# Router pipeline rescheduled between GpSimd and the Vector engine, with the second half's gate work moved to its own semaphore

A Trainium2 kernel in raw Bass, reviewed for correctness before it was run.

## The reference

~~~python
import numpy as np
import jax
import jax.numpy as jnp
def _softmax(x, axis=-1):
    return jax.nn.softmax(x, axis=axis)
def _gelu(x):
    return jax.nn.gelu(x, approximate=True)
def _silu(x):
    return jax.nn.silu(x)
def _sigmoid(x):
    return jax.nn.sigmoid(x)
def _layernorm(x, axis=-1, eps=1e-05):
    m = jnp.mean(x, axis=axis, keepdims=True)
    v = jnp.var(x, axis=axis, keepdims=True)
    return (x - m) / jnp.sqrt(v + eps)
def _scatter_add(tgt, idx, src, axis=0):
    return tgt.at[idx].add(src)
def _segment_sum(src, seg, n):
    return jax.ops.segment_sum(src, seg, n)
kernel_name = 'mk_metaformer_d1_conv_nchw128_r2_260359'
def setup_inputs(seed: int=0):
    np.random.seed(seed)
    _w = jnp.asarray
    def _rec_inputs():
        import jax
        import jax.numpy as jnp
        _gk = jax.random.key(seed)
        x = -0.0001636 + 1 * jax.random.normal(jax.random.fold_in(_gk, 1), (16, 64, 112, 112), jnp.float32)
        return x
    x = _rec_inputs()
    def _L0_conv_setup():
        import jax, jax.numpy as jnp
        import numpy as np
        key = jax.random.key(seed)
        k1, k2, k3 = jax.random.split(key, 3)
        B, C, H, W = (16, 64, 112, 112)
        x = jax.random.normal(k1, (B, C, H, W), dtype=jnp.float32)
        fan_in = 2 * 3 * 3
        bound = 1.0 / np.sqrt(fan_in)
        conv_w = jax.random.uniform(k2, (1, 2, 3, 3), jnp.float32, -bound, bound)
        conv_b = jax.random.uniform(k3, (1,), jnp.float32, -bound, bound)
        return {'x': x, 'conv_w': conv_w, 'conv_b': conv_b}
    _L0_conv_all = _L0_conv_setup()
    _L0_conv_in = {k: v for k, v in _L0_conv_all.items() if k in ('conv_w', 'conv_b')}
    del _L0_conv_all
    def _L0_ffn_setup():
        import jax, jax.numpy as jnp
        import numpy as np
        B, N, D, C, E, K = (8, 4096, 64, 64, 8, 2)
        key = jax.random.key(seed)
        k0, k1, k2 = jax.random.split(key, 3)
        x = jax.random.normal(k0, (B, N, D), dtype=jnp.float32)
        router_w = jax.random.normal(k1, (D, E), dtype=jnp.float32) * 0.05
        router_b = jnp.zeros((E,), dtype=jnp.float32)
        expert_w = jax.random.normal(k2, (E, D, C), dtype=jnp.float32) * (1.0 / np.sqrt(D))
        expert_b = jnp.zeros((E, C), dtype=jnp.float32)
        return {'x': x, 'router_w': router_w, 'router_b': router_b, 'expert_w': expert_w, 'expert_b': expert_b}
    _L0_ffn_all = _L0_ffn_setup()
    _L0_ffn_in = {k: v for k, v in _L0_ffn_all.items() if k in ('router_w', 'router_b', 'expert_w', 'expert_b')}
    del _L0_ffn_all
    return {'x': x, 'L0_conv_conv_w': _L0_conv_in['conv_w'], 'L0_conv_conv_b': _L0_conv_in['conv_b'], 'L0_ffn_router_w': _L0_ffn_in['router_w'], 'L0_ffn_router_b': _L0_ffn_in['router_b'], 'L0_ffn_expert_w': _L0_ffn_in['expert_w'], 'L0_ffn_expert_b': _L0_ffn_in['expert_b']}
def reference(x, L0_conv_conv_w, L0_conv_conv_b, L0_ffn_router_w, L0_ffn_router_b, L0_ffn_expert_w, L0_ffn_expert_b):
    import jax
    import jax.numpy as jnp
    def _L0_conv_ref(x, conv_w, conv_b):
        import jax, jax.numpy as jnp
        import numpy as np
        pooled = jnp.stack([jnp.max(x, axis=1), jnp.mean(x, axis=1)], axis=1)
        y = jax.lax.conv_general_dilated(pooled, conv_w, window_strides=(1, 1), padding=((1, 1), (1, 1)), dimension_numbers=('NCHW', 'OIHW', 'NCHW')) + conv_b[None, :, None, None]
        scale = jax.nn.sigmoid(y)
        return x * scale
    def _L0_ffn_ref(x, router_w, router_b, expert_w, expert_b):
        import jax, jax.numpy as jnp
        import numpy as np
        B, N, D, C, E, K = (8, 4096, 64, 64, 8, 2)
        router_probs = jax.nn.softmax(x @ router_w + router_b, axis=-1)
        top_p, top_i = jax.lax.top_k(router_probs, K)
        top_p = top_p / jnp.sum(top_p, axis=-1, keepdims=True)
        expert_out = jnp.einsum('bnd,edc->bnec', x, expert_w) + expert_b
        gathered = jnp.take_along_axis(expert_out, top_i[..., None], axis=2)
        return jnp.einsum('bnk,bnkc->bnc', top_p, gathered)
    def _gn(v, G=32, eps=1e-05):
        B_, C_, H_, W_ = v.shape
        g = v.reshape(B_, G, C_ // G, H_, W_)
        m = jnp.mean(g, axis=(2, 3, 4), keepdims=True)
        s = jnp.var(g, axis=(2, 3, 4), keepdims=True)
        return ((g - m) / jnp.sqrt(s + eps)).reshape(v.shape)
    def _ln_c(v, eps=1e-06):
        m = jnp.mean(v, axis=1, keepdims=True)
        s = jnp.var(v, axis=1, keepdims=True)
        return (v - m) / jnp.sqrt(s + eps)
    def _ln_t(v, eps=1e-05):
        m = jnp.mean(v, axis=-1, keepdims=True)
        s = jnp.var(v, axis=-1, keepdims=True)
        return (v - m) / jnp.sqrt(s + eps)
    def _to_tokens(v):
        B_, C_, H_, W_ = v.shape
        return v.reshape(B_, C_, H_ * W_).transpose(0, 2, 1)
    def _from_tokens(t, like):
        B_, C_, H_, W_ = like.shape
        return t.transpose(0, 2, 1).reshape(B_, C_, H_, W_)
    x = x + _L0_conv_ref(_ln_c(x), L0_conv_conv_w, L0_conv_conv_b)
    t = _to_tokens(x)
    t = t + _L0_ffn_ref(_ln_t(t), L0_ffn_router_w, L0_ffn_router_b, L0_ffn_expert_w, L0_ffn_expert_b)
    x = _from_tokens(t, x)
    return x
_drawn_inputs = setup_inputs
def setup_inputs(seed=0):
    import zlib
    import numpy as np
    out = dict(_drawn_inputs(seed))
    spreads = {'L0_ffn_router_b': (0.0, 0.1), 'L0_ffn_expert_b': (0.0, 0.1)}
    factors = {}
    for name, (base, spread) in spreads.items():
        noise = np.random.default_rng([zlib.crc32(name.encode()), seed]).standard_normal(out[name].shape)
        drawn = base * np.exp(spread * noise) if base else spread * noise
        out[name] = jnp.asarray(drawn.astype(out[name].dtype))
    for name, factor in factors.items():
        out[name] = (out[name] * factor).astype(out[name].dtype)
    return out
~~~

## The kernel before

This version passed the check below.

Parts that the change does not touch are left out, as marked.

~~~python
from contextlib import ExitStack
import numpy as np
import concourse.bass as bass
from concourse import mybir
F32 = mybir.dt.float32
BF16 = mybir.dt.bfloat16
F16 = mybir.dt.float16
ALU = mybir.AluOpType
ACT = mybir.ActivationFunctionType
AX = mybir.AxisListType
B, CH, H, W = 16, 64, 112, 112
E = 8
P = 128
PAIRS = B // 2
ROWS = 8
STEPS = H // ROWS
TOK = ROWS * W
HALF = TOK // 2
GRP = 4
NGRP = ROWS // GRP
KT = E // 2
UNITS = 2 * KT
LN = E + 2
T1N = CH + LN
CC = P + CH + 1
XA = 7
EARLY_LOADS = 4
EARLY = 6
JOIN = 6
QUADS = 4
LAG = 2
QN = 2 * E + 2
SB = 64
QUAD = 32
B_LO = 4
QG, QB_HI, QA, QM = B_LO, B_LO + E, 2 * E, 2 * E + 1
BLOCK, AGAIN = QUAD - QN, QG
D_PAIR = (0, 1, 3, 0, 1, 3)
P_PAIR = 2
ND, NP = 6, 2
D_PLACE = (1, 2, 4, 5, 6, 8)
P_PLACE = (3, 7)
EPS1, EPS2 = 1e-6, 1e-5
BIG = 1e30
ROOT = ("guess", "u_a", "t_a", "q_a", "y_a", "u_b", "w_b")
ROOT_GAIN = 8.0 / 3.0
SQRT_CH = 8.0
R_UNIT = SQRT_CH / ROOT_GAIN
HALF_ROUTER = ("top", "ge", "key", "key_max", "oh1", "dl", "top2", "d", "ge2", "key2", "key_max2", "oh2")
B_LATE = ("ge2_1", "key2_1", "key_max2_1", "oh2_1")
B_DVE = (tuple(n + "1" for n in ROOT) + ("r1", "av", "part_sum", "v2")
         + tuple(n + "2" for n in ROOT) + ("r2", "rho") + tuple(n + "_0" for n in HALF_ROUTER)
         + tuple(n + "_1" for n in HALF_ROUTER if n + "_1" not in B_LATE))
B_POOL = ("lg_0", "bias_0", "lg_1", "bias_1", "m1_0", "m2_0", "qb_0", "qg_0", "m1_1", "m2_1", "qb_1",
          "qg_1")
B_NORM = ("e1", "pool_max", "pool_mean", "am", "e2")
B_ACT = ("sig", "wide_0", "qa_0", "g1_0", "g2_0", "wide2_0", "wide_1", "g1_1", "g2_1", "qa_1", "wide2_1")
GUESS = 0x5F3759DF
def bias_col(e):
    return e if e < B_LO else E + e
def rows_of(b, copy, col):
    base = b * SB + copy * QUAD
    low = col - AGAIN * copy
    return [base + col] + ([base + QN + low] if 0 <= low < BLOCK else [])
def bias_rows(b):
    low = [0 if e < B_LO else 1 for e in range(0, E, B_LO)]
    plain = [rows_of(b, 0, bias_col(e))[0] for e in range(0, E, B_LO)]
    plain += [rows_of(b, c, bias_col(e))[1] for e, c in zip(range(0, E, B_LO), low)]
    return plain, [rows_of(b, 1, bias_col(e))[0] for e in range(0, E, B_LO)]
def constant_arrays():
# ... lines 71 to 99 left out
def gated_expert_program(nc, x, conv_w, conv_b, router_w, router_b, expert_w, expert_b, const_f, const_g, out):
    xv = x.rearrange("(q b) c h w -> q (b c) (h w)", b=2)
    ov = out.rearrange("(q b) c h w -> q (b c) (h w)", b=2)
    with ExitStack() as ctx:
        def sb(name, shape, dt=F32):
            return ctx.enter_context(nc.sbuf_tensor(name, shape, dt))
        def ps(name, shape, dt=F32):
            return ctx.enter_context(nc.psum_tensor(name, shape, dt))
        def sem(name):
            return ctx.enter_context(nc.semaphore(name))
# ... lines 110 to 158 left out
        key_max = sb("key_max", [W, 2 * H], BF16)
        g1 = sb("g1", [W, 2 * H])
        g2 = sb("g2", [W, 2 * H])
        lg = sb("lg", [W, 2 * H, E])
        band_part = lg[:, :, :].rearrange("w n e -> w (n e)")[:, 0:W]
        dl = sb("dl", [W, 2 * H, E])
        key = sb("key", [W, 2 * H, E], BF16)
        oh1 = sb("oh1", [W, 2 * H, E], BF16)
        ge = sb("ge", [W, 2 * H, E], BF16)
        oh2 = sb("oh2", [W, 2 * H, E], BF16)
        q = sb("q", [W, H, 2 * QN])
        parts = sb("parts", [W, 2, ROWS, 2 * SB], F16)
# ... lines 171 to 188 left out
        setup_ones = sem("setup_ones")
        ld_xa = [sem(f"ld_xa{i}") for i in range(XA)]
        ld_xd = [sem(f"ld_xd{i}") for i in range(2)]
        ld_xc = [sem(f"ld_xc{i}") for i in range(2)]
        stored = [sem(f"stored{i}") for i in range(2)]
        centred = sem("centred")
        centred_out = sem("centred_out")
        squared = sem("squared")
        maxed = sem("maxed")
        summed = sem("summed")
        joined = sem("joined")
        b_act = sem("b_act")
        b_dve = sem("b_dve")
        b_late = sem("b_late")
        b_pool = sem("b_pool")
        b_norm = sem("b_norm")
        pool_squared = sem("pool_squared")
        convolved = sem("convolved")
        part1 = sem("part1")
        rest1 = sem("rest1")
        turned = sem("turned")
        s_ready = sem("s_ready")
        spread_d = sem("spread_d")
        spread_p = sem("spread_p")
        gate_out = sem("gate_out")
        scaled_d = sem("scaled_d")
        scaled_p = sem("scaled_p")
        a1_spread = sem("a1_spread")
        a1_out = sem("a1_out")
        scaled_x = sem("scaled_x")
        mixed = sem("mixed")
        final = sem("final")
        FIRST_LOADS, LOADS, BIAS_LOADS = 3 * 16, 5 * 16, 12 * 16
        POOL_SETUP = 5 + 1 + 6 * 5 + 1 + 4
        def at(r, first, per, n):
            return (r - first) * per + n
        def due(count):
            return count > 0
        def a_at(r, per_step, step, n):
            if r >= PAIRS:
                return PAIRS * STEPS * per_step
            return at(r, 0, per_step * STEPS, per_step * step + n)
        def b_at(r, per_round, n):
            return at(r, 1, per_round, n)
        def c_at(r, per_step, v, n):
            return at(r, 2, per_step * STEPS, per_step * v + n)
        def slot_at(r, v, add):
            return at(r, 2, add * STEPS // 2, add * (v // 2 + 1))
        def on(r, v):
            return 0 <= (r - 2) * STEPS + v < PAIRS * STEPS
        JOINS = 2
        b_sem = {B_DVE: b_dve, B_LATE: b_late, B_NORM: b_norm, B_POOL: b_pool, B_ACT: b_act}
        def squared_at(r, step, n):
            if r == 0:
                return step * QUADS // NGRP + min(n, QUADS // NGRP)
            steps = min(r, PAIRS) * STEPS + (step if r < PAIRS else 0)
            return QUADS * steps - STEPS * QUADS // NGRP + (n if r < PAIRS else 0)
        def summed_at(r, step, g):
            if r == 0:
                return NGRP * step + g + 1
            return NGRP * STEPS + step + (step + 1) // 2 + 1 + (1 - step % 2 if g == 1 else 0)
        def b_done(eng, r, ops, name):
            if due(count := b_at(r, len(ops), ops.index(name) + 1)):
                eng.wait_ge(b_sem[ops], count)
        ROOT_END = {1: "t_a1", 2: "y_a1", 3: "r1", 6: "v2", 7: "t_a2", 8: "y_a2", 9: "rho"}
        HALF_END = {12: "top_0", 13: "ge_0", 14: "key_max_0", 15: "oh1_0", 16: "dl_0", 17: "d_0", 18: "ge2_0",
                    19: "key2_0", 20: "key_max2_0", 21: "oh2_0", 22: "top_1", 23: "ge_1", 24: "key_max_1",
                    25: "oh1_1", 26: "dl_1", 27: "d_1"}
        LATE_END = {0: "ge2_1", 4: "key_max2_1", 5: "oh2_1"}
        def vector_place(eng, r, place):
            if r <= PAIRS and place in ROOT_END:
                b_done(eng, r, B_DVE, ROOT_END[place])
            if place in HALF_END and (r == PAIRS and place % 2 == 1 or place == 15) and r <= PAIRS:
                b_done(eng, r, B_DVE, HALF_END[place])
            if PAIRS <= r <= PAIRS + 1 and place in LATE_END:
                b_done(eng, r - 1, B_LATE, LATE_END[place])
        def centre_pairs(r):
            early = [moe, gb[:, 0:2, :], gb[:, 2:4, :], tm]
            return [tm] if r >= 2 else early[0:4 - r]
        def centre_pair(r, step, g):
            pairs = centre_pairs(r)
            pair = pairs[(NGRP * step + g) % len(pairs)]
            return pair[0:W, :, 0:GRP * T1N].rearrange("w b (j n) -> w b j n", j=GRP)
        def read_out(eng, r, step, g):
            if due(count := a_at(r, NGRP, step, g)):
                eng.wait_ge(centred_out, count)
        def logits_at(step):
            return (early_l, step * ROWS) if step < EARLY else (logit_mean, step * ROWS)
        def stats_at(step):
            n = step % STEPS
            return (early_s if n < EARLY else stats), 2 * ROWS * n
        def quadrants(v):
            return parts[:, v % 2, :, :].rearrange("w j (i k) -> w (j i) k", k=QUAD) \
# ... lines 282 to 291 left out
        by_image = "w (h b) -> w b h"
        first, second = slice(0, H), slice(H, 2 * H)
        def wide(t, rows=slice(0, 2 * H)):
            return t[:, rows].unsqueeze(2).to_broadcast([W, rows.stop - rows.start, E])
        prios = prio[:, :].unsqueeze(1).to_broadcast([W, H, E])
        block = ctx.enter_context(nc.Block())
        @block.sync
        def _(sp):
# ... lines 300 to 302 left out
            def load_xd(r, pairs, v):
                if due(count := c_at(r, ND, v - 2, ND)):
                    sp.wait_ge(scaled_d, count)
                pair = pairs[2] if v >= 0 else pairs[3]
                cols = slice((v % STEPS) * TOK, (v % STEPS + 1) * TOK)
                for b in range(2):
# ... lines 309 to 311 left out
            def load_xc(r, pairs, v):
                if due(count := c_at(r, NP, v - 2, NP)):
                    sp.wait_ge(scaled_p, count)
                pair = pairs[2] if v >= 0 else pairs[3]
                src = xv[bass.ds(pair, 1), :, (v % STEPS) * TOK:(v % STEPS + 1) * TOK].rearrange("a p t -> p (a t)")
                sp.dma_start(xc[:, v % 2, :], src).then_inc(ld_xc[v % 2], 16)
# ... lines 318 to 372 left out
        def _(pe):
# ... lines 374 to 417 left out
            def spread_for_dve(r, v, i):
# ... lines 419 to 424 left out
                else:
                    before = {1: 0, 2: 2, 4: 3, 5: 5}[i]
                    if due(count := c_at(r, ND, v, before)):
                        pe.wait_ge(scaled_d, count)
                spread(v, D_PAIR[i], i // 3, 1 if i in (0, 3) else 0).then_inc(spread_d, 1)
            def spread_for_pool(r, v, j):
                if j == 0:
# ... lines 432 to 555 left out
        def _(dve):
# ... lines 557 to 582 left out
            def scale_unit(r, v, i):
# ... lines 584 to 592 left out
                dve.tensor_tensor(gx[:, i, :, :], gb[:, 2 * slot:2 * slot + 2, 0:HALF],
                                  xd[:, v % 2, :, c * HALF:(c + 1) * HALF], ALU.mult).then_inc(scaled_d, 1)
            def finish(r, v, c):
                sl = v % 2
# ... lines 597 to 603 left out
                cols = slice(c * HALF, (c + 1) * HALF)
                dve.tensor_tensor(ot[:, sl, cols], moe[:, c, 0:HALF], tt[:, sl, cols], ALU.add).then_inc(final, 1)
            def own(r, name):
                b_done(dve, r, B_DVE, name)
            def largest(to, of, rows):
                return dve.tensor_reduce(to[:, rows], of[:, rows, :], AX.X, ALU.max)
            def at_top(of, t, rows):
                return dve.tensor_tensor(ge[:, rows, :], of[:, rows, :], wide(t, rows), ALU.is_ge)
            def tie_key(r, h, rows):
                own(r, f"ge_{h}")
                dve.tensor_tensor(key[:, rows, :], ge[:, rows, :], prios, ALU.mult).then_inc(b_dve, 1)
            def first_of_ties(r, h, rows):
                own(r, f"key_{h}")
                largest(key_max, key, rows).then_inc(b_dve, 1)
            def second_tie_key(r, h, rows, group):
                b_done(dve, r, group, f"ge2_{h}")
                dve.tensor_tensor(key[:, rows, :], ge[:, rows, :], prios, ALU.mult).then_inc(b_sem[group], 1)
            def second_of_ties(r, h, rows, group):
                b_done(dve, r, group, f"key2_{h}")
                largest(key_max, key, rows).then_inc(b_sem[group], 1)
            def first_expert(r, h, rows):
                b_done(dve, r, B_ACT, f"wide_{h}")
                dve.tensor_tensor(oh1[:, rows, :], prios, ge[:, rows, :], ALU.is_equal).then_inc(b_dve, 1)
            def logits_left(r, h, rows):
                own(r, f"oh1_{h}")
                dve.scalar_tensor_tensor(out=dl[:, rows, :], in0=oh1[:, rows, :], scalar=-BIG, in1=lg[:, rows, :],
                                         op0=ALU.mult, op1=ALU.add).then_inc(b_dve, 1)
            def second_logit(r, h, rows):
                own(r, f"dl_{h}")
                largest(top2, dl, rows).then_inc(b_dve, 1)
                own(r, f"top2_{h}")
                dve.tensor_tensor(gap[:, rows], top2[:, rows], top[:, rows], ALU.subtract).then_inc(b_dve, 1)
            def second_at_top(r, h, rows, group):
                own(r, f"top2_{h}")
                at_top(dl, top2, rows).then_inc(b_sem[group], 1)
            def second_expert(r, h, rows, group):
                b_done(dve, r, B_ACT, f"wide2_{h}")
                dve.tensor_tensor(oh2[:, rows, :], prios, ge[:, rows, :], ALU.is_equal).then_inc(b_sem[group], 1)
            def half_router(r, h, place):
                rows = (first, second)[h]
                if place == 0:
                    b_done(dve, r, B_POOL, f"bias_{h}")
                    largest(top, lg, rows).then_inc(b_dve, 1)
                elif place == 1:
                    own(r, f"top_{h}")
                    at_top(lg, top, rows).then_inc(b_dve, 1)
                elif place == 2:
                    tie_key(r, h, rows)
# ... lines 652 to 658 left out
                elif place == 6:
                    second_at_top(r, h, rows, B_DVE)
                elif place == 7:
                    second_tie_key(r, h, rows, B_DVE)
                elif place == 8:
                    second_of_ties(r, h, rows, B_DVE)
                else:
                    second_expert(r, h, rows, B_DVE)
            def late_router(r, place):
                if place == 0:
                    second_at_top(r, 1, second, B_LATE)
                elif place == 4:
                    second_tie_key(r, 1, second, B_LATE)
                    second_of_ties(r, 1, second, B_LATE)
                elif place == 5:
                    second_expert(r, 1, second, B_LATE)
            def root_guess(r, n):
                b_done(dve, r, B_NORM, f"e{n}")
                dve.tensor_scalar(p_int, e_int, -0.5, float(GUESS), ALU.mult, ALU.add).then_inc(b_dve, 1)
            def square_times_e(r, n, before, tag, scalar):
                own(r, before)
                dve.tensor_tensor(u[:, :], p[:, :], p[:, :], ALU.mult).then_inc(b_dve, 1)
                own(r, f"u_{tag}{n}")
                dve.scalar_tensor_tensor(out=u[:, :], in0=u[:, :], scalar=scalar, in1=e[:, :],
                                         op0=ALU.mult, op1=ALU.mult).then_inc(b_dve, 1)
            def third_order(r, n):
                own(r, f"t_a{n}")
                dve.scalar_tensor_tensor(out=u[:, :], in0=u[:, :], scalar=-10.0 / 3.0, in1=u[:, :],
                                         op0=ALU.add, op1=ALU.mult).then_inc(b_dve, 1)
                own(r, f"q_a{n}")
                dve.scalar_tensor_tensor(out=p[:, :], in0=u[:, :], scalar=5.0, in1=p[:, :],
                                         op0=ALU.add, op1=ALU.mult).then_inc(b_dve, 1)
            def second_order(r, n, to):
                square_times_e(r, n, f"y_a{n}", "b", -0.5 / ROOT_GAIN ** 2)
                own(r, f"w_b{n}")
                dve.scalar_tensor_tensor(out=to[:, :], in0=u[:, :], scalar=1.5, in1=p[:, :],
                                         op0=ALU.add, op1=ALU.mult).then_inc(b_dve, 1)
            def affine(r):
                b_done(dve, r, B_ACT, "sig")
                if due(count := b_at(r, len(B_ACT), 0)):
                    dve.wait_ge(b_act, count)
                dve.scalar_tensor_tensor(out=av, in0=sig[:, :], scalar=R_UNIT, in1=r1[:, :],
                                         op0=ALU.mult, op1=ALU.mult).then_inc(b_dve, 1)
                own(r, "av")
                dve.scalar_tensor_tensor(out=part_sum[:, :], in0=av, scalar=1.0, in1=stats[:, 1, :],
                                         op0=ALU.add, op1=ALU.mult).then_inc(b_dve, 1)
                own(r, "part_sum")
                dve.scalar_tensor_tensor(out=v2[:, :], in0=av, scalar=1.0, in1=part_sum[:, :],
                                         op0=ALU.add, op1=ALU.mult).then_inc(b_dve, 1)
            def scale(r):
                own(r, "r2")
                if due(count := b_at(r - 1, len(B_POOL), 0)):
                    dve.wait_ge(b_pool, count)
                dve.scalar_tensor_tensor(out=rhos[:, r % 2, :], in0=av, scalar=1.0, in1=r2[:, :],
                                         op0=ALU.add, op1=ALU.mult).then_inc(b_dve, 1)
            def gate(r, step, late):
                place = 2 * step + late
                if place == 1:
                    root_guess(r, 1)
                    square_times_e(r, 1, "guess1", "a", 1.0)
                elif place == 2:
                    third_order(r, 1)
                elif place == 3:
                    second_order(r, 1, r1)
                elif place == 6:
                    affine(r)
                elif place == 7:
                    root_guess(r, 2)
                    square_times_e(r, 2, "guess2", "a", 1.0)
                elif place == 8:
                    third_order(r, 2)
                elif place == 9:
                    second_order(r, 2, r2)
                    scale(r)
                elif 12 <= place < 22:
                    half_router(r, 0, place - 12)
                elif place >= 22:
                    half_router(r, 1, place - 22)
            def early_body(r, Bp):
                for step in range(STEPS):
                    channel_max(r, step, 0)
                    if step > 0 and (not Bp or step % 2 == 1):
                        channel_sum(r, step - 1, 1)
                    if step == 0 and Bp:
                        channel_sum(r - 1, STEPS - 1, 1)
                    if Bp:
                        gate(r, step, False)
                    if Bp and step == 4:
                        dve.wait_ge(setup_pe, 2)
                        dve.tensor_scalar(wc[:, :], tm[:, 1, 0:KT * CH], R_UNIT, None, ALU.mult).then_inc(setup_dve, 1)
                    channel_max(r, step, 1)
                    channel_sum(r, step, 0)
# ... lines 751 to 791 left out
        def _(act):
# ... lines 793 to 795 left out
            def centred_to_sbuf(r, step, g):
                if g == 0:
                    if due(count := a_at(r, NGRP, step - 1, 0)):
                        act.wait_ge(maxed, count)
                    if due(count := squared_at(r, step - 1, 0)):
                        act.wait_ge(squared, count)
                    if r == 0 and step > 1 or r == 1 and step < 2:
                        act.wait_ge(pool_squared, r * STEPS + step - 1)
                    if step == 0:
                        if due(count := at(r, 0, JOINS, 0)):
                            act.wait_ge(joined, count)
                    if step in (EARLY, STEPS // 2) and r > 0:
                        b_done(act, r, B_POOL, "lg_0" if step == EARLY else "lg_1")
                if due(count := a_at(r, NGRP, step, g + 1)):
                    act.wait_ge(centred, count)
# ... lines 811 to 817 left out
            def square(r, step, quad):
                if quad % 2 == 0:
                    if due(count := a_at(r, NGRP, step, quad // 2 + 1)):
                        act.wait_ge(centred_out, count)
                    if due(count := squared_at(r, step, quad - 2)):
                        act.wait_ge(squared, count)
                    if r == 1 or r == 2 and step == 0:
                        act.wait_ge(summed, summed_at(r, step - 1, quad // 2) if step > 0 else
                                    summed_at(r - 1, STEPS - 1, quad // 2))
                to, lo = stats_at(step)
                for n in range(GRP * quad, GRP * (quad + 1)):
                    last = act.activation(sq[:, n, :], xct[:, step % 2, n, :], ACT.Square,
                                          accum_out=to[:, 1, lo + n:lo + n + 1])
                last.then_inc(squared, 1)
            def square_group(r, step, g):
                act.wait_ge(centred_out, a_at(r, NGRP, step, g + 1))
                if r > 0 or step > 0:
                    act.wait_ge(summed, summed_at(r, step - 1, g) if step > 0 else summed_at(r - 1, STEPS - 1, g))
                if step > 0:
                    act.wait_ge(squared, squared_at(r, step - 1, 2 * (g + 1)))
                cols = slice(2 * GRP * g, 2 * GRP * (g + 1))
                act.activation(sq[:, cols, :], xct[:, step % 2, cols, :], ACT.Square).then_inc(squared, 2)
            def part_one(r, v):
                if due(count := c_at(r, 1, v - 2, 1)):
                    act.wait_ge(turned, count)
                if v in (0, STEPS // 2):
                    h = 2 * v // STEPS
                    if due(count := b_at(r, len(B_POOL), B_POOL.index(f"qg_{h}") + 1 - len(B_POOL))):
                        act.wait_ge(b_pool, count)
                    if due(count := b_at(r, len(B_ACT), B_ACT.index(f"qa_{h}") + 1 - len(B_ACT))):
                        act.wait_ge(b_act, count)
                act.activation(quadrants(v)[:, :, :, 0:QN], q_blocks(v, 0, QN), ACT.Copy).then_inc(part1, 1)
            def turned_to_sbuf(r, v):
                if due(count := c_at(r, 1, v, 1)):
                    act.wait_ge(turned, count)
                if due(count := c_at(r, UNITS, v - 2, 7)):
                    act.wait_ge(mixed, count)
                act.activation(s[:, v % 2, :], turn_out[:, 0:TOK], ACT.Copy).then_inc(s_ready, 1)
            def gate_to_sbuf(r, v, j):
                if due(count := c_at(r, NP, v, j + 1)):
                    act.wait_ge(spread_p, count)
                if due(count := c_at(r, NP, v - 1, j + 1)):
                    act.wait_ge(scaled_p, count)
                act.activation(gs[:, j, :, :], gb[:, 2:4, 0:HALF], ACT.Copy).then_inc(gate_out, 1)
# ... lines 862 to 868 left out
            def join_early(r):
                if r > 0:
                    b_done(act, r, B_POOL, "lg_0")
                if due(count := a_at(r, NGRP, EARLY, 0)):
                    act.wait_ge(maxed, count)
# ... lines 874 to 880 left out
            def gate_of_conv(r):
                if due(count := b_at(r, 1, 1)):
                    act.wait_ge(convolved, count)
                act.activation(sig[:, :].rearrange(by_image, b=2), conv_out.rearrange("w (b h) -> w b h", b=2),
                               ACT.Sigmoid, bias=cb[:, :], scale=1.0).then_inc(b_act, 1)
            def affine_to_q(r, h):
                rows = (first, second)[h]
                if due(count := c_at(r, 1, (h + 1) * STEPS // 2, 0)):
                    act.wait_ge(rest1, count)
                b_done(act, r, B_NORM, "am")
                act.activation(q_tokens[:, rows, QA:QA + 2], avm[:, :, rows].rearrange("w k n -> w n k"), ACT.Copy) \
                   .then_inc(b_act, 1)
            def widen(r, h, again):
                rows = (first, second)[h]
                b_done(act, r, B_LATE if again and h == 1 else B_DVE, f"key_max{again}_{h}")
                act.activation(ge[:, rows, :], wide(key_max, rows), ACT.Copy).then_inc(b_act, 1)
            def gates(r, h):
                rows = (first, second)[h]
                b_done(act, r, B_DVE, f"d_{h}")
                act.activation(g1[:, rows], gap[:, rows], ACT.Sigmoid, scale=-1.0).then_inc(b_act, 1)
                act.activation(g2[:, rows], gap[:, rows], ACT.Sigmoid, scale=1.0).then_inc(b_act, 1)
            def router(r, step):
                if step == 7:
# ... lines 904 to 987 left out
        def _(pool):
# ... lines 989 to 1011 left out
            def setup_of_biases():
                link(pool.tensor_copy(bh[:, :], bias_base))
                link(pool.tensor_tensor(bias_base, bias_base, low_row.to_broadcast([P, P]), ALU.mult))
                link(pool.tensor_tensor(bh[:, :], bh[:, :], high_sign.to_broadcast([P, P]), ALU.mult))
                link(pool.tensor_tensor(bw[:, :], bias_base, bh[:, :], ALU.add))
            pool.wait_ge(ld_first, FIRST_LOADS)
            for step in range(STEPS):
# ... lines 1019 to 1029 left out
            def scale_unit(r, v, j):
# ... lines 1031 to 1037 left out
                pool.tensor_tensor(gx[:, ND + j, :, :], gs[:, j, :, :],
                                   xd[:, v % 2, :, j * HALF:(j + 1) * HALF], ALU.mult).then_inc(scaled_p, 1)
            def rest_one(r, v):
                if due(count := c_at(r, 1, v, 1)):
# ... lines 1042 to 1044 left out
            def scale_x(r, v):
# ... lines 1046 to 1050 left out
                if due(count := c_at(r, 2, v - 2, 2)):
                    pool.wait_ge(final, count)
                pool.tensor_tensor(tt[:, sl, :], xc[:, sl, :], a1s[:, sl, :], ALU.mult).then_inc(scaled_x, 1)
            def own(r, name):
                b_done(pool, r, B_POOL, name)
            def bias_cols(rows):
                cols = q_tokens[:, rows, 0:QA]
                return bass.AP(cols.tensor, cols.offset, [cols.ap[0], [QN, H], [QB_HI, 2], [1, B_LO]])
            def halves(t, rows):
                return t[:, rows, :].rearrange("w n (i e) -> w n i e", i=2)
            def logits_scaled(r, h):
                rows = (first, second)[h]
                if h == 0:
                    b_done(pool, r, B_DVE, "rho")
                    if due(count := b_at(r, len(B_POOL), 0)):
                        pool.wait_ge(b_pool, count)
                    if due(count := at(r, 0, JOINS, 0)):
                        pool.wait_ge(joined, count)
                pool.tensor_tensor(lg[:, rows, :].rearrange("w (h b) e -> w h b e", b=2),
                                   logit_mean[:, h * H // 2:(h + 1) * H // 2, :, 0:E],
                                   rhos[:, r % 2, rows].rearrange("w (h b) -> w h b", b=2).unsqueeze(3)
                                   .to_broadcast([W, H // 2, 2, E]), ALU.mult).then_inc(b_pool, 1)
            def logits_biased(r, h):
                rows = (first, second)[h]
                own(r, f"lg_{h}")
                pool.tensor_tensor(lg[:, rows, :], lg[:, rows, :],
                                   brb[:, :].unsqueeze(1).to_broadcast([W, H, E]), ALU.add).then_inc(b_pool, 1)
            def first_gates(r, h):
                rows = (first, second)[h]
                b_done(pool, r, B_DVE, f"dl_{h}")
                b_done(pool, r, B_ACT, f"g1_{h}")
                pool.tensor_tensor(lg[:, rows, :], oh1[:, rows, :], wide(g1, rows), ALU.mult).then_inc(b_pool, 1)
            def second_gates(r, h):
                rows = (first, second)[h]
                b_done(pool, r, (B_DVE, B_LATE)[h], f"oh2_{h}")
                b_done(pool, r, B_ACT, f"g2_{h}")
                pool.tensor_tensor(dl[:, rows, :], oh2[:, rows, :], wide(g2, rows), ALU.mult).then_inc(b_pool, 1)
            def summed_gates(r, h):
                rows = (first, second)[h]
                own(r, f"m2_{h}")
                if due(count := c_at(r, 1, (h + 1) * STEPS // 2, 0)):
                    pool.wait_ge(part1, count)
                    pool.wait_ge(rest1, count)
                pool.tensor_tensor(bias_cols(rows), halves(lg, rows), halves(dl, rows), ALU.add).then_inc(b_pool, 1)
            def scaled_gates(r, h):
                rows = (first, second)[h]
                own(r, f"qb_{h}")
                rho = rhos[:, r % 2, rows].unsqueeze(2).unsqueeze(3).to_broadcast([W, H, 2, B_LO])
                pool.tensor_tensor(q_tokens[:, rows, QG:QG + E].rearrange("w n (i e) -> w n i e", i=2),
                                   bias_cols(rows), rho, ALU.mult).then_inc(b_pool, 1)
            def root_of(r, n, of):
                if n == 1:
                    pool.wait_ge(squared, squared_at(r, 0, 0))
                    if r <= 2:
                        pool.wait_ge(summed, summed_at(r - 1, STEPS - 1, 1))
                    if due(count := at(r, 0, JOINS, 0)):
                        pool.wait_ge(joined, count)
                    if due(count := b_at(r, len(B_DVE), 0)):
                        pool.wait_ge(b_dve, count)
                else:
                    b_done(pool, r, B_DVE, "v2")
                pool.tensor_tensor(e[:, :], of, powers[:, n - 1:n].to_broadcast([W, 2 * H]), ALU.add) \
                    .then_inc(b_norm, 1)
            def to_pool(r):
                b_done(pool, r, B_DVE, "r1")
                if due(count := a_at(r, NGRP, 0, 0)):
                    pool.wait_ge(maxed, count)
                if due(count := at(r, 0, JOINS, 0)):
                    pool.wait_ge(joined, count)
                if due(count := b_at(r, 1, 0)):
                    pool.wait_ge(convolved, count)
                pool.tensor_tensor(pooled[:, 0, :, 1:H + 1], stats[:, 0, :].rearrange(by_image, b=2),
                                   r1[:, :].rearrange(by_image, b=2), ALU.mult).then_inc(b_norm, 1)
                pool.tensor_tensor(pooled[:, 1, :, 1:H + 1], logit_mean[:, :, :, E + 1].rearrange("w h b -> w b h"),
                                   r1[:, :].rearrange(by_image, b=2), ALU.mult).then_inc(b_norm, 1)
            def affine_of_mean(r):
                b_done(pool, r, B_DVE, "av")
                pool.tensor_tensor(am.rearrange("w (h b) -> w h b", b=2), av.rearrange("w (h b) -> w h b", b=2),
                                   logit_mean[:, :, :, E], ALU.mult).then_inc(b_norm, 1)
            def router(r, step):
                if step == 0:
                    root_of(r, 1, stats[:, 1, :])
                elif step == 3:
                    affine_of_mean(r)
                    root_of(r, 2, v2[:, :])
                elif step == 5:
                    logits_scaled(r, 0)
                    logits_biased(r, 0)
                elif step == 6:
                    logits_scaled(r, 1)
                elif step == 9:
                    first_gates(r, 0)
                elif step == 11:
                    second_gates(r, 0)
                elif step == 12:
                    summed_gates(r, 0)
                elif step == 13:
                    scaled_gates(r, 0)
            def router_late(r, step):
                if step == 7:
                    logits_biased(r, 1)
            def router_tail(r, step):
                if step == 0:
                    first_gates(r, 1)
                elif step == 2:
                    second_gates(r, 1)
                elif step == 4:
                    summed_gates(r, 1)
                    scaled_gates(r, 1)
            def early_body(r):
                for step in range(STEPS):
                    router(r, step)
                    router_late(r, step)
                    if step == 1:
                        to_pool(r)
            def body(r, Bp, steps=STEPS, tail=True):
                for step in range(steps):
                    v = step - LAG
                    cur, ahead, parting = on(r, v), on(r, v + 1), on(r, v + 2)
                    if cur:
                        vector_place(pool, r, 2 * step)
                        scale_unit(r, v, 1)
# ... lines 1173 to 1182 left out
                    if ahead:
                        scale_unit(r, v + 1, 0)
                        scale_x(r, v + 1)
                    if Bp and step == 1:
                        to_pool(r)
            early_body(1)
# ... lines 1189 to 1194 left out
_INS = ['x', 'L0_conv_conv_w', 'L0_conv_conv_b', 'L0_ffn_router_w', 'L0_ffn_router_b', 'L0_ffn_expert_w',
        'L0_ffn_expert_b']
_OUT = ((B, CH, H, W), 'float32')
def kernel(**inputs):
# ... lines 1199 to 1204 left out
    for name, a in named:
        arrays[f"in_{name}_dram"] = a
        args.append(nc.dram_tensor(f"in_{name}_dram", a.shape, mybir.dt.from_np(a.dtype), kind="ExternalInput").ap())
    args.append(nc.dram_tensor("out_0_dram", _OUT[0], mybir.dt.from_np(np.dtype(_OUT[1])), kind="ExternalOutput").ap())
# ... lines 1209 to 1212 left out
~~~

## The change

The change spreads the per-round routing work more evenly over the steps. Half 0's logits are scaled and biased a step earlier, so the Vector engine can start its top-2 search at place 11 and split the tie key and its reduction into separate places. Half 1's bias add and the tail's gate sums move to later steps. The four half-1 gate operations now run after the next round's `lg_0`, so they get a semaphore of their own, `b_gate`, and every wait that relied on a full `b_pool` round is restated. GpSimd also waits on a few more Vector places.

~~~diff
--- before.py
+++ after.py
@@ -50,10 +50,10 @@
 B_LATE = ("ge2_1", "key2_1", "key_max2_1", "oh2_1")
 B_DVE = (tuple(n + "1" for n in ROOT) + ("r1", "av", "part_sum", "v2")
          + tuple(n + "2" for n in ROOT) + ("r2", "rho") + tuple(n + "_0" for n in HALF_ROUTER)
          + tuple(n + "_1" for n in HALF_ROUTER if n + "_1" not in B_LATE))
-B_POOL = ("lg_0", "bias_0", "lg_1", "bias_1", "m1_0", "m2_0", "qb_0", "qg_0", "m1_1", "m2_1", "qb_1",
-          "qg_1")
+B_POOL = ("lg_0", "bias_0", "lg_1", "bias_1", "m1_0", "m2_0", "qb_0", "qg_0")
+B_GATE = ("m1_1", "m2_1", "qb_1", "qg_1")
 B_NORM = ("e1", "pool_max", "pool_mean", "am", "e2")
 B_ACT = ("sig", "wide_0", "qa_0", "g1_0", "g2_0", "wide2_0", "wide_1", "g1_1", "g2_1", "qa_1", "wide2_1")
 GUESS = 0x5F3759DF
 def bias_col(e):
@@ -200,8 +200,9 @@
         b_act = sem("b_act")
         b_dve = sem("b_dve")
         b_late = sem("b_late")
         b_pool = sem("b_pool")
+        b_gate = sem("b_gate")
         b_norm = sem("b_norm")
         pool_squared = sem("pool_squared")
         convolved = sem("convolved")
         part1 = sem("part1")
@@ -236,9 +237,9 @@
             return at(r, 2, add * STEPS // 2, add * (v // 2 + 1))
         def on(r, v):
             return 0 <= (r - 2) * STEPS + v < PAIRS * STEPS
         JOINS = 2
-        b_sem = {B_DVE: b_dve, B_LATE: b_late, B_NORM: b_norm, B_POOL: b_pool, B_ACT: b_act}
+        b_sem = {B_DVE: b_dve, B_LATE: b_late, B_NORM: b_norm, B_POOL: b_pool, B_GATE: b_gate, B_ACT: b_act}
         def squared_at(r, step, n):
             if r == 0:
                 return step * QUADS // NGRP + min(n, QUADS // NGRP)
             steps = min(r, PAIRS) * STEPS + (step if r < PAIRS else 0)
@@ -250,16 +251,16 @@
         def b_done(eng, r, ops, name):
             if due(count := b_at(r, len(ops), ops.index(name) + 1)):
                 eng.wait_ge(b_sem[ops], count)
         ROOT_END = {1: "t_a1", 2: "y_a1", 3: "r1", 6: "v2", 7: "t_a2", 8: "y_a2", 9: "rho"}
-        HALF_END = {12: "top_0", 13: "ge_0", 14: "key_max_0", 15: "oh1_0", 16: "dl_0", 17: "d_0", 18: "ge2_0",
+        HALF_END = {11: "top_0", 12: "ge_0", 13: "key_0", 14: "key_max_0", 15: "oh1_0", 16: "dl_0", 17: "d_0", 18: "ge2_0",
                     19: "key2_0", 20: "key_max2_0", 21: "oh2_0", 22: "top_1", 23: "ge_1", 24: "key_max_1",
                     25: "oh1_1", 26: "dl_1", 27: "d_1"}
         LATE_END = {0: "ge2_1", 4: "key_max2_1", 5: "oh2_1"}
         def vector_place(eng, r, place):
             if r <= PAIRS and place in ROOT_END:
                 b_done(eng, r, B_DVE, ROOT_END[place])
-            if place in HALF_END and (r == PAIRS and place % 2 == 1 or place == 15) and r <= PAIRS:
+            if place in HALF_END and (r == PAIRS or place in (15, 19)) and r <= PAIRS:
                 b_done(eng, r, B_DVE, HALF_END[place])
             if PAIRS <= r <= PAIRS + 1 and place in LATE_END:
                 b_done(eng, r - 1, B_LATE, LATE_END[place])
         def centre_pairs(r):
@@ -708,8 +709,9 @@
             def scale(r):
                 own(r, "r2")
                 if due(count := b_at(r - 1, len(B_POOL), 0)):
                     dve.wait_ge(b_pool, count)
+                b_done(dve, r - 2, B_GATE, "qg_1")
                 dve.scalar_tensor_tensor(out=rhos[:, r % 2, :], in0=av, scalar=1.0, in1=r2[:, :],
                                          op0=ALU.add, op1=ALU.mult).then_inc(b_dve, 1)
             def gate(r, step, late):
                 place = 2 * step + late
@@ -729,9 +731,17 @@
                     third_order(r, 2)
                 elif place == 9:
                     second_order(r, 2, r2)
                     scale(r)
-                elif 12 <= place < 22:
+                elif place == 11:
+                    half_router(r, 0, 0)
+                elif place == 12:
+                    half_router(r, 0, 1)
+                elif place == 13:
+                    tie_key(r, 0, first)
+                elif place == 14:
+                    first_of_ties(r, 0, first)
+                elif 15 <= place < 22:
                     half_router(r, 0, place - 12)
                 elif place >= 22:
                     half_router(r, 1, place - 22)
             def early_body(r, Bp):
@@ -841,10 +851,9 @@
                 if due(count := c_at(r, 1, v - 2, 1)):
                     act.wait_ge(turned, count)
                 if v in (0, STEPS // 2):
                     h = 2 * v // STEPS
-                    if due(count := b_at(r, len(B_POOL), B_POOL.index(f"qg_{h}") + 1 - len(B_POOL))):
-                        act.wait_ge(b_pool, count)
+                    b_done(act, r - 1, (B_POOL, B_GATE)[h], f"qg_{h}")
                     if due(count := b_at(r, len(B_ACT), B_ACT.index(f"qa_{h}") + 1 - len(B_ACT))):
                         act.wait_ge(b_act, count)
                 act.activation(quadrants(v)[:, :, :, 0:QN], q_blocks(v, 0, QN), ACT.Copy).then_inc(part1, 1)
             def turned_to_sbuf(r, v):
@@ -1065,8 +1074,10 @@
                     if due(count := b_at(r, len(B_POOL), 0)):
                         pool.wait_ge(b_pool, count)
                     if due(count := at(r, 0, JOINS, 0)):
                         pool.wait_ge(joined, count)
+                else:
+                    b_done(pool, r - 1, B_GATE, "qb_1")
                 pool.tensor_tensor(lg[:, rows, :].rearrange("w (h b) e -> w h b e", b=2),
                                    logit_mean[:, h * H // 2:(h + 1) * H // 2, :, 0:E],
                                    rhos[:, r % 2, rows].rearrange("w (h b) -> w h b", b=2).unsqueeze(3)
                                    .to_broadcast([W, H // 2, 2, E]), ALU.mult).then_inc(b_pool, 1)
@@ -1078,27 +1089,27 @@
             def first_gates(r, h):
                 rows = (first, second)[h]
                 b_done(pool, r, B_DVE, f"dl_{h}")
                 b_done(pool, r, B_ACT, f"g1_{h}")
-                pool.tensor_tensor(lg[:, rows, :], oh1[:, rows, :], wide(g1, rows), ALU.mult).then_inc(b_pool, 1)
+                pool.tensor_tensor(lg[:, rows, :], oh1[:, rows, :], wide(g1, rows), ALU.mult).then_inc(b_sem[(B_POOL, B_GATE)[h]], 1)
             def second_gates(r, h):
                 rows = (first, second)[h]
                 b_done(pool, r, (B_DVE, B_LATE)[h], f"oh2_{h}")
                 b_done(pool, r, B_ACT, f"g2_{h}")
-                pool.tensor_tensor(dl[:, rows, :], oh2[:, rows, :], wide(g2, rows), ALU.mult).then_inc(b_pool, 1)
+                pool.tensor_tensor(dl[:, rows, :], oh2[:, rows, :], wide(g2, rows), ALU.mult).then_inc(b_sem[(B_POOL, B_GATE)[h]], 1)
             def summed_gates(r, h):
                 rows = (first, second)[h]
-                own(r, f"m2_{h}")
+                b_done(pool, r, (B_POOL, B_GATE)[h], f"m2_{h}")
                 if due(count := c_at(r, 1, (h + 1) * STEPS // 2, 0)):
                     pool.wait_ge(part1, count)
                     pool.wait_ge(rest1, count)
-                pool.tensor_tensor(bias_cols(rows), halves(lg, rows), halves(dl, rows), ALU.add).then_inc(b_pool, 1)
+                pool.tensor_tensor(bias_cols(rows), halves(lg, rows), halves(dl, rows), ALU.add).then_inc(b_sem[(B_POOL, B_GATE)[h]], 1)
             def scaled_gates(r, h):
                 rows = (first, second)[h]
-                own(r, f"qb_{h}")
+                b_done(pool, r, (B_POOL, B_GATE)[h], f"qb_{h}")
                 rho = rhos[:, r % 2, rows].unsqueeze(2).unsqueeze(3).to_broadcast([W, H, 2, B_LO])
                 pool.tensor_tensor(q_tokens[:, rows, QG:QG + E].rearrange("w n (i e) -> w n i e", i=2),
-                                   bias_cols(rows), rho, ALU.mult).then_inc(b_pool, 1)
+                                   bias_cols(rows), rho, ALU.mult).then_inc(b_sem[(B_POOL, B_GATE)[h]], 1)
             def root_of(r, n, of):
                 if n == 1:
                     pool.wait_ge(squared, squared_at(r, 0, 0))
                     if r <= 2:
@@ -1132,11 +1143,8 @@
                     root_of(r, 1, stats[:, 1, :])
                 elif step == 3:
                     affine_of_mean(r)
                     root_of(r, 2, v2[:, :])
-                elif step == 5:
-                    logits_scaled(r, 0)
-                    logits_biased(r, 0)
                 elif step == 6:
                     logits_scaled(r, 1)
                 elif step == 9:
                     first_gates(r, 0)
@@ -1146,16 +1154,19 @@
                     summed_gates(r, 0)
                 elif step == 13:
                     scaled_gates(r, 0)
             def router_late(r, step):
-                if step == 7:
+                if step == 4:
+                    logits_scaled(r, 0)
+                    logits_biased(r, 0)
+                elif step == 9:
                     logits_biased(r, 1)
             def router_tail(r, step):
                 if step == 0:
                     first_gates(r, 1)
                 elif step == 2:
                     second_gates(r, 1)
-                elif step == 4:
+                elif step == 5:
                     summed_gates(r, 1)
                     scaled_gates(r, 1)
             def early_body(r):
                 for step in range(STEPS):
~~~

## The check

The check is the build for the chip, then a run in the instruction-level simulator with its race detector on. The run must end, and the outputs must be finite and agree with the reference within bounds. The ways it can end:

A. it passes
B. a data race: two accesses to the same memory (SBUF, PSUM or DRAM) that nothing orders, a PSUM bank conflict among them
C. a semaphore race: a wait that different increments can meet, or an increment or clear that is not ordered with a wait and can change what the wait sees
D. deadlock or hang: instructions wait on each other for ever, whether the build finds the cycle, the simulator stops, or the run times out
E. NaN or inf turns up in an output or on the way
F. wrong values: finite, but they differ from the reference by more than the check allows
G. a read of memory that was never written or still holds another tile's data, or an access out of bounds
H. the build refuses the kernel: no space, an operand or instruction that the hardware rules do not allow, or a check of the builder such as low-precision accumulation
I. the chip stops the program with an error

## The review, before the run

**Order of increments on `b_pool` (least trusted).** `b_done` turns a name into a count by its index in the tuple. The tuple therefore has to list operations in GpSimd's program order. `B_POOL` is now `lg_0, bias_0, lg_1, bias_1, m1_0, m2_0, qb_0, qg_0`.

The code after the change issues these in each round:
- step 4, `router_late`: `lg_0`, `bias_0` (counts 1, 2)
- step 6, `router`: `lg_1` (3)
- step 9, `router`: `first_gates(r, 0)`, which is `m1_0`
- step 9, `router_late`: `logits_biased(r, 1)`, which is `bias_1`

`early_body` calls `router(r, step)` and then `router_late(r, step)`. In round 1, `m1_0` therefore makes the fourth increment and `bias_1` the fifth. The tuple says the opposite. Before the change, `bias_1` was at step 7, ahead of `m1_0`, and the two agreed.

**Who depends on it.** At place 22 the Vector engine runs `half_router(r, 1, 0)`. It waits with `b_done(dve, r, B_POOL, f"bias_{h}")`, which is `b_pool >= 4` in round 1, then runs `largest(top, lg, rows)` over the second half of `lg`. Count 4 shows only that `m1_0` has finished writing the first half. `bias_1` still reads and writes `lg[:, second, :]` in place. Later reads of `lg` by `ge_1` and `dl_1` rest on the same wait.

**Another path that might order the two.**
- In round 1 no C work is active: `on(1, v)` is false for every step. So no `scaled_x` or `scaled_p` wait reaches the Vector engine.
- Between places 18 and 21 the Vector engine waits on its own counts and on ACT's `centred_out`, `squared` and `wide2_0`, the last of which follows `key_max2_0`.
- ACT's waits on `b_pool` are `lg_0` and `lg_1`, at most count 3.
- GpSimd's next operation is `m2_0` at step 11. It waits on the Vector engine and releases nothing the Vector engine needs first.

No visible edge puts `bias_1` before `top_1`. The Trainium skill's architecture overview says engines run in parallel and synchronise only through semaphores. In simulated time `bias_1` probably ends about two steps early, so the values may be right; the race detector should still report the pair.

In later rounds a `scaled_x` wait may hide the fault, but the elided body cannot repair round 1.

**Kind of failure.** Only GpSimd increments `b_pool`, in queue order, so no two increments compete for the count. This is an access conflict on `lg`. The count is still reached, so it causes no hang.

**`b_gate`, checked.** Four increments per round: `m1_1, m2_1, qb_1, qg_1`, issued at tail steps 0, 2, 5, 5, in tuple order. `m2_0` and `qb_0` stay counts 6 and 7 of `b_pool`, so their waits remain exact.

**Reuse of `lg` and `dl`, checked.** `lg_1` waits for `qb_1` of the previous round, count `(r-2)*4+3`, issued at step 5 before step 6. `lg_0` still waits for all 8 `b_pool` counts of the previous round. A `dl_1` write follows `lg_1` through count 4, so it follows the old `qb_1` read.

**`rhos`, checked.** `scale(r)` waits `(r-2)*8` on `b_pool` and `(r-2)*4` on `b_gate`. That covers the last reader, `qg_1` of round r-2.

**`part_one`, checked.** `b_done(act, r - 1, ...)` gives the full previous-round count for either half. `qg_1` at step 5 precedes its use at v = 7.

**Places and deadlock.** `top, ge, key, key_max` at places 11 to 14 keep the `B_DVE` order, and `HALF_END` matches. The new GpSimd waits at r = PAIRS need `bias_0` from step 4 and `bias_1` from step 9, both issued earlier. `lg_0` needs `rho` from place 9, so no cycle appears.

**Shapes and numerics.** Operands, dtypes and arithmetic are unchanged.

Chances: A 6%, B 80%, C 5%, D 4%, E 1%, F 3%, G 0.5%, H 0.3%, I 0.2%.

Forecast: B.

## The result

The version failed with a data race.

~~~text
RaceCondition: Single-core race (core 0)
READ(lg) without proper synchronization with prior op WRITE(lg) which is Pool instruction #70, but this READ is only synchronized with Pool instructions through #69.
Prior Instruction I-21485 :  PL TensorTensor wait:S[b_pool]>=3 out=[dt.float32@lg_set+896:[[1792, 112], [1, 896]]] in=[dt.float32@lg_set+896:[[1792, 112], [1, 896]], dt.float32@brb_set:[[8, 112], [0, 112], [1, 8]]] op=AluOpType.add  update:S[b_pool]++1
Current Instruction I-12881 : DVE TensorReduce wait:S[b_pool]>=4 out=[dt.float32@top_set+112:[[224, 112], [1, 112]]] in=[dt.float32@lg_set+896:[[1792, 112], [8, 112], [1, 8]]] op=AluOpType.max axis=AxisListType.X  update:S[b_dve]++1
~~~

## The repair

A later version passed the same check. Against the failing version:

~~~diff
--- before.py
+++ after.py
@@ -45,19 +45,19 @@
 ROOT = ("guess", "u_a", "t_a", "q_a", "y_a", "u_b", "w_b")
 ROOT_GAIN = 8.0 / 3.0
 SQRT_CH = 8.0
 R_UNIT = SQRT_CH / ROOT_GAIN
 HALF_ROUTER = ("top", "ge", "key", "key_max", "oh1", "dl", "top2", "d", "ge2", "key2", "key_max2", "oh2")
 B_LATE = ("ge2_1", "key2_1", "key_max2_1", "oh2_1")
 B_DVE = (tuple(n + "1" for n in ROOT) + ("r1", "av", "part_sum", "v2")
          + tuple(n + "2" for n in ROOT) + ("r2", "rho") + tuple(n + "_0" for n in HALF_ROUTER)
          + tuple(n + "_1" for n in HALF_ROUTER if n + "_1" not in B_LATE))
-B_POOL = ("lg_0", "bias_0", "lg_1", "bias_1", "m1_0", "m2_0", "qb_0", "qg_0")
+B_POOL = ("lg_0", "bias_0", "lg_1", "m1_0", "bias_1", "m2_0", "qb_0", "qg_0")
 B_GATE = ("m1_1", "m2_1", "qb_1", "qg_1")
 B_NORM = ("e1", "pool_max", "pool_mean", "am", "e2")
 B_ACT = ("sig", "wide_0", "qa_0", "g1_0", "g2_0", "wide2_0", "wide_1", "g1_1", "g2_1", "qa_1", "wide2_1")
 GUESS = 0x5F3759DF
 def bias_col(e):
     return e if e < B_LO else E + e
 def rows_of(b, copy, col):
     base = b * SB + copy * QUAD
     low = col - AGAIN * copy
~~~

## Why

**The fault.** `b_done` turns an operation's name into a semaphore count by its position in a tuple: `b_at(r, len(ops), ops.index(name) + 1)`. The count is right only if the tuple lists the operations in the order in which the engine increments the semaphore. The change moved `logits_biased(r, 1)` from step 7 to step 9 in `router_late`. Step 9 of `router` already held `first_gates(r, 0)`, and `early_body` calls `router(r, step)` before `router_late(r, step)`. `B_POOL` still listed `"bias_1", "m1_0"` in that order.

**The counts in round 1.** `b_at(1, 8, n)` is `n`. GpSimd increments `b_pool` in this order:
- `lg_0` makes 1 and `bias_0` makes 2, at step 4.
- `lg_1` makes 3, at step 6.
- `m1_0` makes 4, at step 9, from `router`.
- `bias_1` makes 5, at step 9, from `router_late`.

The tuple gives `bias_1` the count 4. At place 22 the Vector engine runs `b_done(dve, r, B_POOL, f"bias_{h}")`, a wait for 4, then `largest(top, lg, rows)` over the second half. That wait is met by `m1_0`, which writes the first half of `lg`. Nothing then orders the read after the in-place add of `bias_1`.

**The tool's message.** The prior instruction waits for `S[b_pool]>=3`, which is `own(r, "lg_1")`, and writes `lg_set+896`. The offset 896 is 112 × 8, the start of the second half. With `brb` as its second input and `op=AluOpType.add`, it is `bias_1`. The current instruction is the `TensorReduce` with `wait:S[b_pool]>=4`, writing `top_set+112`. The values 3 and 4 place both in round 1; round 2 would give 11 and 12.

The write is Pool instruction #70 and the read is ordered only through #69. In `early_body`, `m1_0` comes directly before `bias_1`, which fits #69.

**The repair.** One line changes: `B_POOL` becomes `"lg_0", "bias_0", "lg_1", "m1_0", "bias_1", ...`. The name `bias_1` now gives 5, so `top_1` waits for the add itself. This is a cure and not a silencing, because the wait now covers the write that the read depends on. `ge_1` and `dl_1`, which also read the second half of `lg`, follow `top_1` in the `b_dve` chain and are covered with it.

No other count that the printed lines wait on moves. `lg_0`, `bias_0` and `lg_1` stay 1 to 3, `m2_0`, `qb_0` and `qg_0` stay 6 to 8, and no line printed above waits on `m1_0` by name. The wait for 5 adds no cycle: `m1_0` needs `dl_0` and `g1_0`, both produced without `top_1`.

The shown repair touches nothing else, so the `b_gate` split, the restated waits and the new places passed the check as they stood in the failing version.

**Not settled.** The report names round 1 only. The calls to the router functions in GpSimd's `body` are left out above, so whether later rounds raced too is not shown. Nor is it shown whether the values of the failing run were wrong.

## On a chip

The missing order is real on a chip too: if `bias_1` ran late, the Vector engine would take its maximum over logits without some of their biases and could pick the wrong second-half experts. The Trainium skill's page "Trainium Architecture — The Big Picture" says engines synchronise only through semaphores and calls unsynchronised access to the same memory a real hazard. The code puts `bias_1` at step 9 and the read at place 22, which is step 11, so the add may often finish first; no chip run is shown.

## The review in hindsight

The review named the right letter, the right pair and the right round. The deciding step was to write out GpSimd's increments in program order and set them beside the tuple: "`m1_0` therefore makes the fourth increment and `bias_1` the fifth. The tuple says the opposite." It then looked for another path that could order the two before forecasting a race. It also separated B from C correctly, because only GpSimd increments `b_pool`, in queue order.

One sentence was looser than the code allows: "ACT's waits on `b_pool` are `lg_0` and `lg_1`, at most count 3." `part_one` also waits on `b_pool`, through `b_done(act, r - 1, ...)`. It does no harm to the argument, since that wait belongs to work that is not active in round 1.

The intent has a slip of its own. It says the four half-1 gate operations run after the next round's `lg_0`, but `router_tail` issues `m1_1` at step 0 and `m2_1` at step 2, before `lg_0` at step 4. Only `qb_1` and `qg_1`, at step 5, come after it.

## What to carry to other kernels

Where a wait count comes from an operation's position in a list, any move of an operation to another step must be checked against that list. Write out the increments of one round in the engine's program order, including the order of calls within one step, and compare them name by name. A count one too low is reached wherever the right count would be, so that wait does not hang; it can be met by a neighbouring operation, and the consumer can run ahead of its real producer.
